# Filler matmuls on the tensor engine's queue across the setup, graph-convolution, attention and LSTM phases

A Trainium2 kernel in raw Bass, reviewed for correctness before it was run.

## The reference

~~~python
import numpy as np
import jax
import jax.numpy as jnp
def _softmax(x, axis=-1):
    return jax.nn.softmax(x, axis=axis)
def _gelu(x):
    return jax.nn.gelu(x, approximate=True)
def _silu(x):
    return jax.nn.silu(x)
def _sigmoid(x):
    return jax.nn.sigmoid(x)
def _layernorm(x, axis=-1, eps=1e-05):
    m = jnp.mean(x, axis=axis, keepdims=True)
    v = jnp.var(x, axis=axis, keepdims=True)
    return (x - m) / jnp.sqrt(v + eps)
def _scatter_add(tgt, idx, src, axis=0):
    return tgt.at[idx].add(src)
def _segment_sum(src, seg, n):
    return jax.ops.segment_sum(src, seg, n)
kernel_name = 'mk_adj_resnorm_d4_adj_r2_0f46ea'
def setup_inputs(seed: int=0):
    np.random.seed(seed)
    _w = jnp.asarray
    def _rec_inputs():
        import jax
        import jax.numpy as jnp
        _gk = jax.random.key(seed)
        x = -0.0003929 + 0.9999 * jax.random.normal(jax.random.fold_in(_gk, 1), (32, 256, 128), jnp.float32)
        _a = jax.random.bernoulli(jax.random.fold_in(_gk, 2), 0.015625, (256, 256))
        _a = jnp.logical_or(_a, jnp.swapaxes(_a, -1, -2))
        _a = jnp.logical_or(_a, jnp.eye(256, dtype=bool))
        _af = _a.astype(jnp.float32)
        _af = _af / jnp.maximum(_af.sum(-1, keepdims=True), 1.0)
        adj = _af
        return (x, adj)
    x, adj = _rec_inputs()
    def _L0_gnn_setup():
        import jax, jax.numpy as jnp
        import numpy as np
        B, N, D = (128, 256, 128)
        def _make_adj(k):
            a = jax.random.uniform(k, (N, N), dtype=jnp.float32)
            mask = (jax.random.uniform(jax.random.fold_in(k, 1), (N, N)) < 4.0 / N).astype(jnp.float32)
            a = a * mask
            return a / (a.sum(axis=1, keepdims=True) + 1e-08)
        key = jax.random.key(seed)
        ks = jax.random.split(key, 8)
        x = jax.random.normal(ks[0], (B, N, D), dtype=jnp.float32)
        adj_in = _make_adj(ks[1])
        adj_out = _make_adj(ks[2])
        bias_in = jax.random.normal(ks[3], (N, D), dtype=jnp.float32) * 0.02
        bias_out = jax.random.normal(ks[4], (N, D), dtype=jnp.float32) * 0.02
        gate_w_in = jax.random.normal(ks[5], (D, 1), dtype=jnp.float32) * 0.02
        gate_b_in = jnp.zeros((N, 1), dtype=jnp.float32)
        gate_w_out = jax.random.normal(ks[6], (D, 1), dtype=jnp.float32) * 0.02
        gate_b_out = jnp.zeros((N, 1), dtype=jnp.float32)
        loop_gate = jax.random.normal(ks[7], (D, 1), dtype=jnp.float32) * 0.02
        return {'x': x, 'adj_in': adj_in, 'adj_out': adj_out, 'bias_in': bias_in, 'bias_out': bias_out, 'gate_w_in': gate_w_in, 'gate_b_in': gate_b_in, 'gate_w_out': gate_w_out, 'gate_b_out': gate_b_out, 'loop_gate': loop_gate}
    _L0_gnn_all = _L0_gnn_setup()
    _L0_gnn_in = {k: v for k, v in _L0_gnn_all.items() if k in ('bias_in', 'bias_out', 'gate_w_in', 'gate_b_in', 'gate_w_out', 'gate_b_out', 'loop_gate')}
    del _L0_gnn_all
    def _L1_gnn_setup():
        import jax, jax.numpy as jnp
        import numpy as np
        EPS = 1e-05
        def _batchnorm(x, gamma, beta):
            mu = jnp.mean(x, axis=0)
            var = jnp.var(x, axis=0)
            return (x - mu) * jax.lax.rsqrt(var + EPS) * gamma + beta
        key = jax.random.key(seed)
        ks = jax.random.split(key, 4)
        b, n, d, h, o = (32, 1024, 128, 256, 128)
        features = jax.random.normal(ks[0], (b, n, d), dtype=jnp.float32)
        A = jax.random.uniform(ks[1], (n, n), dtype=jnp.float32)
        lim1 = float(np.sqrt(6.0 / (d + h)))
        W1 = jax.random.uniform(ks[2], (h, d), minval=-lim1, maxval=lim1, dtype=jnp.float32)
        b1 = jnp.zeros((h,), jnp.float32)
        lim2 = float(np.sqrt(6.0 / (h + o)))
        W2 = jax.random.uniform(ks[3], (o, h), minval=-lim2, maxval=lim2, dtype=jnp.float32)
        b2 = jnp.zeros((o,), jnp.float32)
        g1 = jnp.ones((h,), jnp.float32)
        be1 = jnp.zeros((h,), jnp.float32)
        g2 = jnp.ones((o,), jnp.float32)
        be2 = jnp.zeros((o,), jnp.float32)
        return {'features': features, 'A': A, 'W1': W1, 'b1': b1, 'g1': g1, 'be1': be1, 'W2': W2, 'b2': b2, 'g2': g2, 'be2': be2}
    _L1_gnn_all = _L1_gnn_setup()
    _L1_gnn_in = {k: v for k, v in _L1_gnn_all.items() if k in ('W1', 'b1', 'g1', 'be1', 'W2', 'b2', 'g2', 'be2')}
    del _L1_gnn_all
    def _L2_gnn_setup():
        import jax, jax.numpy as jnp
        import numpy as np
        ALPHA = 0.2
        key = jax.random.key(seed)
        k1, k2, k3, k4 = jax.random.split(key, 4)
        B, N, Fin, Fout = (8, 1024, 128, 128)
        h = jax.random.normal(k1, (B, N, Fin), dtype=jnp.float32)
        adj = jax.random.randint(k2, (N, N), 0, 2).astype(jnp.float32)
        adj = jnp.maximum(adj, jnp.eye(N, dtype=jnp.float32))
        def xavier(k, shape, gain=1.414):
            fan_in, fan_out = (shape[0], shape[1])
            a = gain * np.sqrt(6.0 / (fan_in + fan_out))
            return jax.random.uniform(k, shape, dtype=jnp.float32, minval=-a, maxval=a)
        W = xavier(k3, (Fin, Fout))
        a = xavier(k4, (2 * Fout, 1))
        return {'h': h, 'adj_matrix': adj, 'W': W, 'a': a}
    _L2_gnn_all = _L2_gnn_setup()
    _L2_gnn_in = {k: v for k, v in _L2_gnn_all.items() if k in ('W', 'a')}
    del _L2_gnn_all
    def _L3_gnn_setup():
        import jax, jax.numpy as jnp
        import numpy as np
        B, T, D, H = (64, 1024, 128, 128)
        MAX_SKIP = 4
        def _lstm_last(Wih, Whh, bih, bhh, xs):
            N, _, Hd = xs.shape
            bias = bih + bhh
            def step(carry, x_t):
                h, c = carry
                g = x_t @ Wih.T + h @ Whh.T + bias
                i, f, gg, o = jnp.split(g, 4, axis=-1)
                c = jax.nn.sigmoid(f) * c + jax.nn.sigmoid(i) * jnp.tanh(gg)
                h = jax.nn.sigmoid(o) * jnp.tanh(c)
                return ((h, c), None)
            init = (jnp.zeros((N, Hd), xs.dtype), jnp.zeros((N, Hd), xs.dtype))
            (h_last, _), _ = jax.lax.scan(step, init, jnp.swapaxes(xs, 0, 1))
            return h_last
        key = jax.random.key(seed)
        ks = jax.random.split(key, 8)
        s = 0.05
        x = jax.random.normal(ks[0], (B, T, D), jnp.float32)
        adj = jax.random.uniform(ks[1], (T, T), jnp.float32) / T
        Wg0 = jax.random.normal(ks[2], (D, H), jnp.float32) * s
        bg0 = jnp.zeros((H,), jnp.float32)
        Wg1 = jax.random.normal(ks[3], (H, H), jnp.float32) * s
        bg1 = jnp.zeros((H,), jnp.float32)
        Wih = jax.random.normal(ks[4], (MAX_SKIP, 4 * H, H), jnp.float32) * s
        Whh = jax.random.normal(ks[5], (MAX_SKIP, 4 * H, H), jnp.float32) * s
        bih = jax.random.normal(ks[6], (MAX_SKIP, 4 * H), jnp.float32) * s
        bhh = jax.random.normal(ks[7], (MAX_SKIP, 4 * H), jnp.float32) * s
        return dict(x=x, adj=adj, Wg0=Wg0, bg0=bg0, Wg1=Wg1, bg1=bg1, Wih=Wih, Whh=Whh, bih=bih, bhh=bhh)
    _L3_gnn_all = _L3_gnn_setup()
    _L3_gnn_in = {k: v for k, v in _L3_gnn_all.items() if k in ('Wg0', 'bg0', 'Wg1', 'bg1', 'Wih', 'Whh', 'bih', 'bhh')}
    del _L3_gnn_all
    return {'x': x, 'adj': adj, 'L0_gnn_bias_in': _L0_gnn_in['bias_in'], 'L0_gnn_bias_out': _L0_gnn_in['bias_out'], 'L0_gnn_gate_w_in': _L0_gnn_in['gate_w_in'], 'L0_gnn_gate_b_in': _L0_gnn_in['gate_b_in'], 'L0_gnn_gate_w_out': _L0_gnn_in['gate_w_out'], 'L0_gnn_gate_b_out': _L0_gnn_in['gate_b_out'], 'L0_gnn_loop_gate': _L0_gnn_in['loop_gate'], 'L1_gnn_W1': _L1_gnn_in['W1'], 'L1_gnn_b1': _L1_gnn_in['b1'], 'L1_gnn_g1': _L1_gnn_in['g1'], 'L1_gnn_be1': _L1_gnn_in['be1'], 'L1_gnn_W2': _L1_gnn_in['W2'], 'L1_gnn_b2': _L1_gnn_in['b2'], 'L1_gnn_g2': _L1_gnn_in['g2'], 'L1_gnn_be2': _L1_gnn_in['be2'], 'L2_gnn_W': _L2_gnn_in['W'], 'L2_gnn_a': _L2_gnn_in['a'], 'L3_gnn_Wg0': _L3_gnn_in['Wg0'], 'L3_gnn_bg0': _L3_gnn_in['bg0'], 'L3_gnn_Wg1': _L3_gnn_in['Wg1'], 'L3_gnn_bg1': _L3_gnn_in['bg1'], 'L3_gnn_Wih': _L3_gnn_in['Wih'], 'L3_gnn_Whh': _L3_gnn_in['Whh'], 'L3_gnn_bih': _L3_gnn_in['bih'], 'L3_gnn_bhh': _L3_gnn_in['bhh']}
def reference(x, adj, L0_gnn_bias_in, L0_gnn_bias_out, L0_gnn_gate_w_in, L0_gnn_gate_b_in, L0_gnn_gate_w_out, L0_gnn_gate_b_out, L0_gnn_loop_gate, L1_gnn_W1, L1_gnn_b1, L1_gnn_g1, L1_gnn_be1, L1_gnn_W2, L1_gnn_b2, L1_gnn_g2, L1_gnn_be2, L2_gnn_W, L2_gnn_a, L3_gnn_Wg0, L3_gnn_bg0, L3_gnn_Wg1, L3_gnn_bg1, L3_gnn_Wih, L3_gnn_Whh, L3_gnn_bih, L3_gnn_bhh):
    import jax
    import jax.numpy as jnp
    def _L0_gnn_ref(x, adj_in, adj_out, bias_in, bias_out, gate_w_in, gate_b_in, gate_w_out, gate_b_out, loop_gate):
        import jax, jax.numpy as jnp
        import numpy as np
        B, N, D = (128, 256, 128)
        def _make_adj(k):
            a = jax.random.uniform(k, (N, N), dtype=jnp.float32)
            mask = (jax.random.uniform(jax.random.fold_in(k, 1), (N, N)) < 4.0 / N).astype(jnp.float32)
            a = a * mask
            return a / (a.sum(axis=1, keepdims=True) + 1e-08)
        msg_in = (jnp.einsum('nm,bmd->bnd', adj_in, x) + bias_in) * jax.nn.sigmoid(x @ gate_w_in + gate_b_in)
        msg_out = (jnp.einsum('nm,bmd->bnd', adj_out, x) + bias_out) * jax.nn.sigmoid(x @ gate_w_out + gate_b_out)
        msg_loop = x * jax.nn.sigmoid(x @ loop_gate)
        return jax.nn.relu(msg_in + msg_out + msg_loop)
    def _L1_gnn_ref(features, A, W1, b1, g1, be1, W2, b2, g2, be2):
        import jax, jax.numpy as jnp
        import numpy as np
        EPS = 1e-05
        def _batchnorm(x, gamma, beta):
            mu = jnp.mean(x, axis=0)
            var = jnp.var(x, axis=0)
            return (x - mu) * jax.lax.rsqrt(var + EPS) * gamma + beta
        b, n, d = features.shape
        A_norm = A + jnp.eye(n, dtype=A.dtype)
        deg = jnp.sum(A_norm, axis=0) + jnp.sum(A_norm, axis=1) - jnp.diagonal(A_norm)
        dinv = jax.lax.rsqrt(deg)
        A_hat = A_norm * dinv[:, None] * dinv[None, :]
        agg = jnp.einsum('nm,bmd->bnd', A_hat, features)
        x = agg.reshape(-1, d)
        h = jax.nn.relu(_batchnorm(x @ W1.T + b1, g1, be1))
        out = h @ W2.T + b2
        out = _batchnorm(out, g2, be2)
        return out.reshape(b, n, -1)
    def _L2_gnn_ref(h, adj_matrix, W, a):
        import jax, jax.numpy as jnp
        import numpy as np
        ALPHA = 0.2
        Fout = W.shape[1]
        Wh = jnp.einsum('bnf,fo->bno', h, W)
        a1, a2 = (a[:Fout, 0], a[Fout:, 0])
        s1 = Wh @ a1
        s2 = Wh @ a2
        e = s1[:, :, None] + s2[:, None, :]
        e = jnp.where(e >= 0, e, ALPHA * e)
        e = jnp.where(adj_matrix[None] == 0, -jnp.inf, e)
        attention = jax.nn.softmax(e, axis=-1)
        h_prime = jnp.einsum('bij,bjo->bio', attention, Wh)
        return h_prime
    def _L3_gnn_ref(x, adj, Wg0, bg0, Wg1, bg1, Wih, Whh, bih, bhh):
        import jax, jax.numpy as jnp
        import numpy as np
        B, T, D, H = (64, 1024, 128, 128)
        MAX_SKIP = 4
        def _lstm_last(Wih, Whh, bih, bhh, xs):
            N, _, Hd = xs.shape
            bias = bih + bhh
            def step(carry, x_t):
                h, c = carry
                g = x_t @ Wih.T + h @ Whh.T + bias
                i, f, gg, o = jnp.split(g, 4, axis=-1)
                c = jax.nn.sigmoid(f) * c + jax.nn.sigmoid(i) * jnp.tanh(gg)
                h = jax.nn.sigmoid(o) * jnp.tanh(c)
                return ((h, c), None)
            init = (jnp.zeros((N, Hd), xs.dtype), jnp.zeros((N, Hd), xs.dtype))
            (h_last, _), _ = jax.lax.scan(step, init, jnp.swapaxes(xs, 0, 1))
            return h_last
        h = jax.nn.relu(jnp.einsum('ts,bsh->bth', adj, x @ Wg0 + bg0))
        h = jax.nn.relu(jnp.einsum('ts,bsh->bth', adj, h @ Wg1 + bg1))
        Bv, Tv, Hd = h.shape
        for p in range(1, MAX_SKIP + 1):
            nw = Tv // p
            wins = h[:, :nw * p, :].reshape(Bv * nw, p, Hd)
            last = _lstm_last(Wih[p - 1], Whh[p - 1], bih[p - 1], bhh[p - 1], wins)
            idx = jnp.arange(nw) * p + (p - 1)
            h = h.at[:, idx, :].set(last.reshape(Bv, nw, Hd))
        return h
    x = _layernorm(x + _L0_gnn_ref(x, adj, adj, L0_gnn_bias_in, L0_gnn_bias_out, L0_gnn_gate_w_in, L0_gnn_gate_b_in, L0_gnn_gate_w_out, L0_gnn_gate_b_out, L0_gnn_loop_gate), axis=-1)
    x = _layernorm(x + _L1_gnn_ref(x, adj, L1_gnn_W1, L1_gnn_b1, L1_gnn_g1, L1_gnn_be1, L1_gnn_W2, L1_gnn_b2, L1_gnn_g2, L1_gnn_be2), axis=-1)
    x = _layernorm(x + _L2_gnn_ref(x, adj, L2_gnn_W, L2_gnn_a), axis=-1)
    x = _layernorm(x + _L3_gnn_ref(x, adj, L3_gnn_Wg0, L3_gnn_bg0, L3_gnn_Wg1, L3_gnn_bg1, L3_gnn_Wih, L3_gnn_Whh, L3_gnn_bih, L3_gnn_bhh), axis=-1)
    return x
_drawn_inputs = setup_inputs
def setup_inputs(seed=0):
    import zlib
    import numpy as np
    out = dict(_drawn_inputs(seed))
    spreads = {'L0_gnn_gate_b_in': (0.0, 0.8),
     'L0_gnn_gate_b_out': (0.0, 0.8),
     'L1_gnn_b1': (0.0, 0.8),
     'L1_gnn_g1': (1.0, 0.2),
     'L1_gnn_be1': (0.0, 0.1),
     'L1_gnn_b2': (0.0, 0.8),
     'L1_gnn_g2': (1.0, 0.2),
     'L1_gnn_be2': (0.0, 0.1),
     'L3_gnn_bg0': (0.0, 0.8),
     'L3_gnn_bg1': (0.0, 0.8)}
    factors = {'L0_gnn_bias_in': 8.0,
     'L0_gnn_bias_out': 8.0,
     'L0_gnn_gate_w_in': 4.631,
     'L0_gnn_gate_w_out': 5.154,
     'L0_gnn_loop_gate': 3.483,
     'L3_gnn_Wg0': 8.0,
     'L3_gnn_Wg1': 8.0,
     'L3_gnn_Wih': 7.008,
     'L3_gnn_Whh': 8.0,
     'L3_gnn_bih': 2.851,
     'L3_gnn_bhh': 2.907}
    for name, (base, spread) in spreads.items():
        noise = np.random.default_rng([zlib.crc32(name.encode()), seed]).standard_normal(out[name].shape)
        drawn = base * np.exp(spread * noise) if base else spread * noise
        out[name] = jnp.asarray(drawn.astype(out[name].dtype))
    for name, factor in factors.items():
        out[name] = (out[name] * factor).astype(out[name].dtype)
    return out
~~~

## The kernel before

This version passed the check below.

Parts that the change does not touch are left out, as marked.

~~~python
from collections import namedtuple
from contextlib import ExitStack
import concourse.bass as bass
import numpy as np
from concourse import mybir
from concourse.alu_op_type import AluOpType as ALU
F32 = mybir.dt.float32
ACT = mybir.ActivationFunctionType
AX = mybir.AxisListType
P = 128
BATCH, NODES, FEAT = 32, 256, 128
NC = NODES // P
GB = 4
GROUPS = BATCH // GB
TILES = NC * GB
COLS = GB * NODES
HID = 256
HC = HID // P
BANK = 512
SKIPS = 4
NX = 4
EPS = 1e-5
SLOPE = 0.2
MASKED = -1e30
STEPS = [(1, 0, 0, NODES // 2), (1, 0, NODES // 2, NODES // 2)]
for _p in range(2, SKIPS + 1):
    STEPS += [(_p, _s, 0, NODES // _p) for _s in range(_p)]
NSTEP = len(STEPS)
I, F, G, O = range(4)
def gates_of(k):
    return [I, G, O] if STEPS[k][1] == 0 else [I, G, F, O]
GATE_AT = {}
# ... lines 33 to 35 left out
NGATE = len(GATE_AT)
FORGETS = [sum(STEPS[j][1] > 0 for j in range(k)) for k in range(NSTEP + 1)]
LAST_BEFORE = {p: max(k for k in range(NSTEP) if STEPS[k][0] < p) for p in range(2, SKIPS + 1)}
EARLY = {}
# ... lines 40 to 43 left out
NEARLY = _at
LATER = {}
# ... lines 46 to 50 left out
NLATER = _at
Front = namedtuple("Front", "PA PB AB X2 X2T MS E1 E2 WH Z Z2 kk1 kk2 MX ZM MM EB S4 RD")
def build(nc, x, xt, adj, early_in, later_in, lstm_w, out):
    ctx = ExitStack()
    with ctx:
        def sb(name, shape):
            return ctx.enter_context(nc.sbuf_tensor(name, [P] + shape, F32))
        def sem(name):
            return ctx.enter_context(nc.semaphore(name))
        def reach(eng, s, n):
            if isinstance(n, int) and n <= 0:
                return
            eng.wait_ge(s, n)
        X1 = sb("X1", [GROUPS, TILES * P])
        HB = sb("HB", [HC, GROUPS * COLS])
# ... lines 66 to 68 left out
        HS = late[:, 3, 0:2 * BANK].rearrange("p (k n) -> p k n", k=2)
        ZF = late[:, 3, 2 * BANK:4 * BANK]
        AN = late[:, 0, 0:BANK].rearrange("p (c n) -> p c n", c=NC)
        DGS = late[:, 2, 0:P]
        four = sb("four", [NX, TILES * P])
        XIN = four
        Z2 = four[:, 0]
        OUT = four[:, 2:4]
        one_a = sb("one_a", [COLS])
        one_b = sb("one_b", [COLS])
        AG = S0T = one_b
        one_c = sb("one_c", [COLS])
        U = one_c
        one_d = sb("one_d", [COLS])
        H0T = one_d
        V = [one_d, one_a]
        Z = sb("Z", [TILES * P])
        X2 = sb("X2", [TILES * P])
        Y = sb("Y", [TILES * P])
        V2 = Y
        WH = sb("WH", [TILES, P + 2])
        HT = sb("HT", [2, COLS])
        raw = sb("raw", [8, BANK])
        raw_f = raw[:]
        XT = raw[:].rearrange("p (k r) n -> p k (r n)", k=NX)
        TG = [raw_f[:, q, :] for q in range(4)]
        TC, CA, CF, CELL = (raw_f[:, 4 + q, :] for q in range(4))
        WT = sb("WT", [2, SKIPS * 4, P])
        ident = sb("ident", [P])
        AD = sb("AD", [2, NC, NODES])
        ADJ, ADJT = AD[:, 0], AD[:, 1]
        AHT = sb("AHT", [NC, NODES])
        SUMS = sb("SUMS", [NODES])
        ones = sb("ones", [P])
        NEG = sb("NEG", [NC, NODES])
        early = sb("early", [NEARLY])
# ... lines 105 to 111 left out
        GW = first("GW")
        GBI = first("GBI")
        BIO = first("BIO").rearrange("p (k c d) -> p k c d", k=2, c=NC)
        AR, WTR, W1T, WX = rest("AR"), rest("WTR"), rest("W1T"), rest("WX")
        W2T = rest("W2T").rearrange("p (c d) -> p c d", c=HC)
        WG = rest("WG").rearrange("p (k d) -> p k d", k=2)
        BG1 = rest("BG1")
        WA2 = sb("WA2", [P])
        BL = sb("BL", [SKIPS, 4])
# ... lines 121 to 123 left out
        GZ = sb("GZ", [TILES, 4])
        GT = sb("GT", [TILES, 4])
        GG = [sb(f"GG{k}", [TILES, 4]) for k in range(2)]
        GS = [sb(f"GS{k}", [TILES]) for k in range(2)]
        ST1 = sb("ST1", [HC, GROUPS * 2, 6])
        ST2 = sb("ST2", [GROUPS * 2, 6])
        BN = sb("BN", [8, HC])
        BNM = sb("BNM", [HC, 2])
        STL = [sb(f"STL{k}", [TILES, 6]) for k in range(3)]
        SUM = [sb(f"SUM{k}", [TILES, 2]) for k in range(3)]
        DIF = [sb(f"DIF{k}", [TILES]) for k in range(3)]
        SQD = [sb(f"SQD{k}", [TILES]) for k in range(3)]
        MEAN = [sb(f"MEAN{k}", [TILES]) for k in range(3)]
        VAR = [sb(f"VAR{k}", [TILES]) for k in range(3)]
        RSD = [sb(f"RSD{k}", [TILES]) for k in range(3)]
        OFF = [sb(f"OFF{k}", [TILES]) for k in range(3)]
        MX, ZM, MM, EB, S4, RD = ([sb(f"{n}{k}", [TILES]) for k in range(2)] for n in ("MX", "ZM", "MM", "EB", "S4", "RD"))
        PA = ctx.enter_context(nc.psum_tensor("PA", [P, 2 * BANK], F32))
        PB = ctx.enter_context(nc.psum_tensor("PB", [P, 2 * BANK], F32))
        QQ = ctx.enter_context(nc.psum_tensor("QQ", [P, 4 * BANK], F32))
        Q = [QQ[:, k * BANK:(k + 1) * BANK] for k in range(4)]
        def banks(a, b):
            return [b[:, 0:BANK], b[:, BANK:], a[:, 0:BANK], a[:, BANK:]]
        def tiles(buf, n):
            return buf.rearrange("p (t n) -> p t n", n=n)
        QA, QB = QQ[:, 0:2 * BANK], QQ[:, 2 * BANK:]
        spare = raw[:].rearrange("p k n -> p (k n)")
        flat = four[:].rearrange("p k n -> p (k n)")
        fronts = [
            Front(PA, PB, banks(PA, PB), X2, one_a, MS, E1, E2, WH, Z, Z2, 0, 1, MX[0], ZM[0], MM[0], EB[0], S4[0], RD[0]),
            Front(QA, QB, banks(QA, QB), spare[:, 0:COLS], one_c, tiles(spare[:, COLS:3 * COLS], NODES),
                  tiles(late[:, 3, :], NODES), tiles(HT[:].rearrange("p k n -> p (k n)"), NODES),
# ... lines 156 to 161 left out
        (adj_in, early_ok, later_ok, lstm_in, sent0, sent1,
         ident0, ident_ok, exponent_ok, zero_ok, masks_ok) = (sem(n) for n in (
             "adj_in", "early_ok", "later_ok", "lstm_in", "sent0", "sent1", "ident0", "ident_ok", "exponent_ok", "zero_ok", "masks_ok"))
        x_in = [sem(f"x_in{k}") for k in range(NX)]
        xt_in = [sem(f"xt_in{k}") for k in range(NX)]
        sent = [sent0, sent1]
        setup_pe, setup_dve, setup_step, deg_ok, dinv_ok = (
            sem(n) for n in ("setup_pe", "setup_dve", "setup_step", "deg_ok", "dinv_ok"))
        gate_ps, gate_z, gate_t, gate_g, gate_s = (
            sem(n) for n in ("gate_ps", "gate_z", "gate_t", "gate_g", "gate_s"))
        agg0_ps, loop_ok, bias_a, bias_b, bias_ok, both_ok, mix1, mix3 = (
            sem(n) for n in ("agg0_ps", "loop_ok", "bias_a", "bias_b", "bias_ok", "both_ok", "mix1", "mix3"))
# ... lines 174 to 178 left out
        (yt_ok, y_ps, z1_ok, x2t_ps, x2t_ok, s2_ps, wh_ps, wh_ok, max_ok, s4_ok, eb_a, eb_b, eb_ok, lin_ok, exps_ok,
         e_ok, et_ps, pt_ok, att_ps, rd_ok, z2_ok, sp_ps, sp_ok, y0_ps, y0_ok, h0_ok, y1_ps,
         y1_ok, h1_ps, h1_ok, ht_ps, zf_ok) = (sem(n) for n in (
             "yt_ok", "y_ps", "z1_ok", "x2t_ps", "x2t_ok", "s2_ps", "wh_ps", "wh_ok", "max_ok", "s4_ok", "eb_a",
             "eb_b", "eb_ok", "lin_ok", "exps_ok", "e_ok", "et_ps", "pt_ok", "att_ps", "rd_ok", "z2_ok", "sp_ps",
             "sp_ok", "y0_ps", "y0_ok", "h0_ok", "y1_ps", "y1_ok", "h1_ps", "h1_ok", "ht_ps",
             "zf_ok"))
        g_ps, g_ok, ca_ok, cf_ok, cell_ok, tc_ok, h_ok = (
# ... lines 187 to 196 left out
        ORDER = [(c, b) for c in range(NC) for b in range(GB)]
# ... lines 198 to 207 left out
        def by_batch(buf):
            return buf.rearrange("p (n b) -> p b n", b=GB)
        def pairs(run, first, count):
            assert count % 2 == 0
            return first, count // 2, run
        def upto(n):
            return min(n, GROUPS)
# ... lines 215 to 249 left out
        def _(pool):
# ... lines 251 to 258 left out
            def rstd(k, kk, g):
                pool.wait_ge(ln[k]["var"], g + 1)
                pool.tensor_tensor(RSD[kk][:], VAR[kk][:], pw[:], ALU.pow).then_inc(ln[k]["rstd"], 1)
                if k in (0, 2) or (k == 1 and g < 2):
                    pool.wait_ge(ln[k]["mean"], g + 1)
                    pool.wait_ge(ln[k]["rstd"], g + 1)
# ... lines 265 to 272 left out
                reach(pool, mix1, TILES * (g - 1))
                v = V[g % 2][:].rearrange("p (c b d) -> p c b d", c=NC, b=GB)
                v2 = V2[:].rearrange("p (c b d) -> p c b d", c=NC, b=GB)
                pool.tensor_tensor(v, wide(0), gate(0), ALU.mult).then_inc(bias_a, 1)
                pool.tensor_tensor(v2, wide(1), gate(1), ALU.mult).then_inc(bias_b, 1)
                pool.wait_ge(bias_a, g + 1)
                pool.wait_ge(bias_b, g + 1)
                pool.tensor_tensor(V[g % 2][:], V[g % 2][:], V2[:], ALU.add).then_inc(bias_ok, 1)
            def with_loop(g):
                pool.wait_ge(bias_ok, g + 1)
                pool.wait_ge(loop_ok, TILES * (g + 1))
                pool.tensor_tensor(V[g % 2][:], V[g % 2][:], U[:], ALU.add).then_inc(both_ok, 1)
            pool.wait_ge(early_ok, 16)
            biases(0)
            with_loop(0)
            for g in range(GROUPS):
                if g + 1 < GROUPS:
                    biases(g + 1)
                rstd(0, 0, g)
                if g + 1 < GROUPS:
                    with_loop(g + 1)
            for k in range(2):
                pool.wait_ge(bn_var, k + 1)
                n = HC if k == 0 else 1
                pool.tensor_tensor(BN[:, 1 + 3 * k, 0:n], BN[:, 3 * k, 0:n], pw[:, 0:n], ALU.pow).then_inc(bn_rstd, 1)
            pool.wait_ge(yt_ok, 1)
            def scaled(g):
                if g >= GROUPS:
                    return
                o2 = O2T[:, g * COLS:(g + 1) * COLS]
                pool.tensor_scalar(o2, o2, BN[:, 4, 0:1], BN[:, 5, 0:1], ALU.mult, ALU.add).then_inc(yt_ok, 1)
            def tail(g, par):
                rstd(3, 2, g)
                pool.wait_ge(ln[3]["rstd"], g + 1)
                reach(pool, sent[par], (g - par) * 8)
                for t in range(TILES):
                    pool.tensor_scalar(OUT[:, par, t * P:(t + 1) * P], ZF[:, t * P:(t + 1) * P], MEAN[2][:, t:t + 1],
                                       RSD[2][:, t:t + 1], ALU.add, ALU.mult).then_inc(ln[3]["out"], 1)
            def weights(g):
                f = front(g)
                for b in range(GB):
                    pool.wait_ge(lin_ok, GB * g + b + 1)
                    reach(pool, et_ps, GB * before(g))
                    pool.tensor_tensor(f.E1[:, b:TILES:GB], f.E2[:, b:TILES:GB], f.MS[:, 2 * b:2 * b + 2], ALU.add).then_inc(e_ok, 1)
            def slot(s, par, A, B, L, T):
                if A:
                    rstd(1, 0, s)
                if T:
                    tail(s - 3, 1 - par)
                if A:
                    weights(s)
                    scaled(s + 2)
                    rstd(2, 1, s)
            scaled(1)
            rstd(1, 0, 0)
            rstd(1, 2, 1)
            scaled(2)
            scaled(3)
            weights(0)
            weights(1)
            rstd(2, 1, 0)
            rstd(2, 2, 1)
            slots(slot)
        @block.tensor
        def _(pe):
            def setup():
                pe.wait_ge(ident_ok, 1)
                pe.wait_ge(zero_ok, 2)
                for m in range(NC):
                    pe.matmul(Q[1][:, 0:NODES], ones[:], ADJT[:, m, :], start=(m == 0), stop=(m == NC - 1))
                pe.wait_ge(later_ok, 16)
                pe.matmul(Q[2][:, 0:P + 1], WTR, AR, start=True, stop=True).then_inc(setup_pe, 1)
                pe.wait_ge(setup_dve, 1)
                for c in range(NC):
                    for m in range(NC):
                        mm = pe.transpose(PA[:, m * NODES + c * P:m * NODES + (c + 1) * P], AN[:, c, m * P:(m + 1) * P], ident[:])
                mm.then_inc(setup_pe, 1)
            pe.wait_ge(adj_in, 16)
            def gates(g):
                pe.wait_ge(xt_in[g % NX], 16 * (g // NX + 1))
                if g == 0:
                    pe.wait_ge(early_ok, 16)
                reach(pe, gate_z, g)
                for c, b in ORDER:
                    at = (c * GB + b) * 4
                    mm = pe.matmul(Q[3][:, at:at + 4], turned(XT[:, g % NX], c, b), GW, start=True, stop=True)
                mm.then_inc(gate_ps, 1)
            def neighbours(g):
                pe.wait_ge(x_in[g % NX], 16 * (g // NX + 1))
                reach(pe, mix1, TILES * g)
                for n in range(NC):
                    for m in range(NC):
                        mm = pe.matmul(PB[:, n * BANK:(n + 1) * BANK], ADJT[:, m, n * P:(n + 1) * P],
                                       XIN[:, g % NX, m * BANK:(m + 1) * BANK], start=(m == 0), stop=(m == NC - 1))
                mm.then_inc(agg0_ps, 1)
            def spread(g):
                pe.wait_ge(ln[0]["out"], TILES * (g + 1))
                if g == 0:
                    pe.wait_ge(setup_dve, 2)
                reach(pe, agg1_ok, g)
                for b in range(GB):
                    for m in range(NC):
                        mm = pe.matmul(PA[:, b * NODES:(b + 1) * NODES], tile_of(X1, g, m, b), AHT[:, m, :],
                                       start=(m == 0), stop=(m == NC - 1))
                mm.then_inc(agg1_ps, 1)
            def widen(g):
                pe.wait_ge(agg1_ok, g + 1)
                for r in range(4):
                    q, h = divmod(r, HC)
                    n = 4 * g + r
                    reach(pe, hid_ok, n - 2)
                    pe.matmul(Q[n % 3][:], W1T[:, h * P:(h + 1) * P], AG[:, q * BANK:(q + 1) * BANK],
                              start=True, stop=True).then_inc(hid_ps, 1)
            gates(0)
            pe.wait_ge(adj_in, 16)
            neighbours(0)
            gates(1)
            setup()
            gates(2)
            for g in range(1, GROUPS + 1):
                if g < GROUPS:
                    neighbours(g)
                spread(g - 1)
                if g + 2 < GROUPS:
                    gates(g + 2)
                widen(g - 1)
            pe.wait_ge(hid_ok, 4 * GROUPS)
            def output1(g):
                pe.wait_ge(act_ok, 2 * (g + 1))
                for q in range(2):
                    reach(pe, out2_ok, 2 * (g - 2) + q + 1)
                    for h in range(HC):
                        mm = pe.matmul(Q[2 * (g % 2) + q][:], W2T[:, h, :], HB[:, h, g * COLS + q * BANK:g * COLS + (q + 1) * BANK],
                                       start=(h == 0), stop=(h == HC - 1))
                    mm.then_inc(out2_ps, 1)
            for g in range(GROUPS):
                output1(g)
            def a_residual(g):
                pe.wait_ge(yt_ok, g + 1)
                reach(pe, z2_ok, TILES * before(g))
                for c, b in ORDER:
                    at = g * COLS + b * NODES + c * P
                    mm = pe.transpose(tile(front(g).PA, c, b), O2T[:, at:at + P], ident[:])
                mm.then_inc(y_ps, 1)
            def a_turn(g):
                pe.wait_ge(ln[1]["out"], TILES * (g + 1))
                reach(pe, sp_ok, before(g))
                for c, b in ORDER:
                    mm = pe.transpose(turned(front(g).PA, c, b), tile(front(g).X2, c, b), ident[:])
                mm.then_inc(x2t_ps, 1)
            def a_scores(g):
                pe.wait_ge(x2t_ok, g + 1)
                reach(pe, y0_ok, before(g))
                f = front(g)
                for q in range(2):
                    mm = pe.matmul(f.PB[:, q * BANK:(q + 1) * BANK], WA2[:], f.X2T[:, q * BANK:(q + 1) * BANK],
                                   start=True, stop=True)
                mm.then_inc(s2_ps, 1)
            def a_project(g, c):
                if c:
                    pe.wait_ge(wh_ok, NC * g + c)
                for b in range(GB):
                    mm = pe.matmul(front(g).PA[:, b * NODES:b * NODES + P + 1], turned(front(g).X2T, c, b), WX, start=True, stop=True)
                mm.then_inc(wh_ps, 1)
            def a_turn_e(g):
                f = front(g)
                for b in range(GB):
                    pe.wait_ge(exps_ok, GB * g + b + 1)
                    if b == 0:
                        pe.wait_ge(max_ok, TILES * (g + 1))
                        reach(pe, y1_ok, before(g))
                    if b == 2:
                        pe.wait_ge(wh_ok, NC * (g + 1))
                        reach(pe, h1_ok, before(g))
                    for c in range(NC):
                        for m in range(NC):
                            at = m * NODES + c * P
                            mm = pe.transpose(f.AB[b][:, at:at + P], f.E1[:, c * GB + b, m * P:(m + 1) * P], ident[:])
                    mm.then_inc(et_ps, 1)
            def a_attend(g, batches):
                f = front(g)
                for b in batches:
                    pe.wait_ge(pt_ok, GB * g + b + 1)
                    for c in range(NC):
                        for m in range(NC):
                            mm = pe.matmul(f.AB[b][:, c * NODES:c * NODES + P + 2],
                                           f.MS[:, 2 * b + m, c * P:(c + 1) * P], f.WH[:, m * GB + b, :],
                                           start=(m == 0), stop=(m == NC - 1))
                    mm.then_inc(att_ps, 1)
            def a_spread0(g):
                pe.wait_ge(ln[2]["out"], TILES * (g + 1))
                pe.wait_ge(z1_ok, upto(g + 2))
                for b in range(GB):
                    for m in range(NC):
                        mm = pe.matmul(PA[:, b * NODES:(b + 1) * NODES], tile_of(X1, g, m, b), ADJT[:, m, :],
                                       start=(m == 0), stop=(m == NC - 1))
                mm.then_inc(sp_ps, 1)
            def a_weigh0(g):
                pe.wait_ge(sp_ok, g + 1)
                reach(pe, zf_ok, g - 1)
                for q in range(2):
                    mm = pe.matmul(PB[:, q * BANK:(q + 1) * BANK], WG[:, 0, :], S0T[:, q * BANK:(q + 1) * BANK],
                                   start=True, stop=True)
                mm.then_inc(y0_ps, 1)
            def a_weigh1(g):
                pe.wait_ge(h0_ok, g + 1)
                pe.wait_ge(max_ok, upto(g + 2) * TILES)
                for c, b in ORDER:
                    mm = pe.matmul(tile(PB, c, b), turned(H0T, c, b), WG[:, 1, :], start=True, stop=True)
                mm.then_inc(y1_ps, 1)
            def a_spread1(g):
                pe.wait_ge(y1_ok, g + 1)
                pe.wait_ge(wh_ok, upto(g + 2) * NC)
                for b in range(GB):
                    for m in range(NC):
                        mm = pe.matmul(PA[:, b * NODES:(b + 1) * NODES], tile(Y, m, b), ADJT[:, m, :],
                                       start=(m == 0), stop=(m == NC - 1))
                mm.then_inc(h1_ps, 1)
            def lstm_x(g, par, k):
                p, s, _, nw = STEPS[k]
                if k == 0:
                    pe.wait_ge(h1_ok, g + 1)
                    pe.wait_ge(z2_ok, TILES * 2) if g == 0 else None
                elif s == 0 and p > 1:
                    pe.wait_ge(h_ok, NSTEP * g + LAST_BEFORE[p] + 1)
                for q in gates_of(k):
                    before = max((j for (kk, qq), j in GATE_AT.items() if qq == q and kk < k), default=None)
                    last = max(j for (kk, qq), j in GATE_AT.items() if qq == q)
                    reach(pe, g_ok, NGATE * g + before + 1 if before is not None else NGATE * (g - 1) + last + 1)
                    mm = pe.matmul(steps_view(Q[q], k), WT[:, 0, (p - 1) * 4 + q, :], ht_view(par, k),
                                   start=True, stop=(s == 0))
                    if s == 0:
                        mm.then_inc(g_ps, 1)
            def lstm_h(g, k):
                p, s, _, nw = STEPS[k]
                if s == 0:
                    return
                pe.wait_ge(h_ok, NSTEP * g + k)
                for q in gates_of(k):
                    pe.matmul(Q[q][:, 0:nw * GB], WT[:, 1, (p - 1) * 4 + q, :], HS[:, (k - 1) % 2, 0:nw * GB],
                              start=False, stop=True).then_inc(g_ps, 1)
            def t_turn(g, par):
                pe.wait_ge(h_ok, NSTEP * (g + 1))
                pe.wait_ge(z2_ok, upto(g + 3) * TILES)
                reach(pe, y1_ok, upto(g + 2)) if g + 3 >= GROUPS else None
                for c, b in ORDER:
                    mm = pe.transpose(tile(PB, c, b), by_batch(HT[:, par])[:, b, c * P:(c + 1) * P], ident[:])
                mm.then_inc(ht_ps, 1)
            def slot(s, par, A, B, L, T):
                def x(k):
                    lstm_x(s - 2, par, k) if L else None
                def h(k):
                    lstm_h(s - 2, k) if L else None
                x(0)
                a_residual(s) if A else None
                x(1)
                t_turn(s - 3, 1 - par) if T else None
                a_spread0(s - 1) if B else None
                x(2)
                a_weigh0(s - 1) if B else None
                x(3)
                a_turn(s) if A else None
                h(3)
                if A:
                    a_scores(s)
                    a_project(s, 0)
                x(4)
                a_project(s, 1) if A else None
                x(5)
                h(5)
                x(6)
                a_weigh1(s - 1) if B else None
                h(6)
                a_spread1(s - 1) if B else None
                x(7)
                x(8)
                a_turn_e(s) if A else None
                h(8)
                x(9)
                a_attend(s, range(GB)) if A else None
                h(9)
                x(10)
                h(10)
            pe.wait_ge(bn_ok, 2)
            a_residual(0)
            a_residual(1)
            a_turn(0)
            a_scores(0)
            a_project(0, 0)
            a_turn(1)
            a_project(0, 1)
            a_scores(1)
            a_project(1, 0)
            a_project(1, 1)
            a_turn_e(0)
            a_attend(0, range(GB))
            a_turn_e(1)
            a_spread0(0)
            a_weigh0(0)
            a_attend(1, range(GB))
            a_weigh1(0)
            a_spread1(0)
            pe.wait_ge(lstm_in, 16)
            slots(slot)
        @block.scalar
        def _(act):
            def norm_apply(k, kk, z, to, g):
                act.wait_ge(ln[k]["off"], g + 1)
                for t in range(TILES):
                    act.activation(to[:, t * P:(t + 1) * P], z[:, t * P:(t + 1) * P], ACT.Identity, bias=OFF[kk][:, t:t + 1],
                                   scale=RSD[kk][:, t:t + 1]).then_inc(ln[k]["out"], 1)
            def squash(g):
                act.wait_ge(gate_z, g + 1)
                act.activation(GT[:], GZ[:], ACT.Tanh, scale=0.5).then_inc(gate_t, 1)
            def loops(g):
                act.wait_ge(gate_g, g + 1)
                reach(act, both_ok, g)
                act.wait_ge(x_in[g % NX], 16 * (g // NX + 1))
                for c, b in ORDER:
                    t = c * GB + b
                    act.activation(tile(U, c, b), tile(XIN[:, g % NX], c, b), ACT.Copy,
                                   scale=GG[g % 2][:, t, 2:3]).then_inc(loop_ok, 1)
            def hidden(g):
                act.wait_ge(agg1_ps, g + 1)
                reach(act, hid_ps, 4 * g)
                act.activation(AG[:], PA[:], ACT.Copy).then_inc(agg1_ok, 1)
                for r in range(4):
                    q, h = divmod(r, HC)
                    n = 4 * g + r
                    act.wait_ge(hid_ps, n + 1)
                    act.activation(HB[:, h, g * COLS + q * BANK:g * COLS + (q + 1) * BANK], Q[n % 3][:], ACT.Copy).then_inc(hid_ok, 1)
            squash(0)
            loops(0)
            squash(1)
            for g in range(GROUPS + 1):
                if g + 1 < GROUPS:
                    loops(g + 1)
                if g >= 1:
                    hidden(g - 1)
                norm_apply(0, 0, Z, X1[:, g], g) if g < GROUPS else None
                if g + 2 < GROUPS:
                    squash(g + 2)
            act.wait_ge(bn_ok, 1)
            with act.Fori(0, GROUPS) as g:
                for h in range(HC):
                    v = HB[:, h, bass.ds(g * COLS, COLS)]
                    act.activation(v, v, ACT.Relu, bias=BN[:, 2, h:h + 1], scale=BN[:, 1, h:h + 1]).then_inc(act_ok, 1)
            def a_turned(g):
                act.wait_ge(x2t_ps, g + 1)
                reach(act, wh_ps, NC * before(g))
                act.activation(front(g).X2T[:], front(g).PA[:], ACT.Copy).then_inc(x2t_ok, 1)
            def a_projected(g, c):
                act.wait_ge(wh_ps, NC * g + c + 1)
                reach(act, att_ps, GB * before(g))
                reach(act, eb_ok, before(g))
                act.activation(front(g).WH[:, c * GB:(c + 1) * GB, 0:P + 1],
                               front(g).PA[:].rearrange("p (b n) -> p b n", b=GB)[:, :, 0:P + 1], ACT.Copy).then_inc(wh_ok, 1)
            def a_lin(g, batches):
                act.wait_ge(s4_ok, g + 1)
                act.wait_ge(max_ok, TILES * (g + 1))
                reach(act, e_ok, GB * before(g))
                f = front(g)
                for b in batches:
                    for c in range(NC):
                        t = c * GB + b
                        e = act.activation(f.E2[:, t], f.MS[:, 2 * b + c], ACT.Relu, bias=f.S4[:, t:t + 1], scale=4.0)
                    e.then_inc(lin_ok, 1)
            def a_exps(g, batches):
                act.wait_ge(eb_ok, g + 1)
                f = front(g)
# ... lines 643 to 648 left out
            def a_spread(g):
                act.wait_ge(sp_ps, g + 1)
                reach(act, y0_ps, g)
                act.activation(S0T[:], PA[:], ACT.Copy).then_inc(sp_ok, 1)
            def a_relu(g):
                act.wait_ge(y0_ok, g + 1)
# ... lines 655 to 709 left out
        def _(dve):
            count = [0]
            def done(ins):
                count[0] += 1
                ins.then_inc(setup_step, 1)
                dve.wait_ge(setup_step, count[0])
            def gate_sum(g):
                dve.wait_ge(gate_ps, g + 1)
# ... lines 718 to 720 left out
                dve.tensor_tensor(GZ[:].rearrange("p t q -> p (t q)"), Q[3][:, 0:TILES * 4],
                                  GBI, ALU.add).then_inc(gate_z, 1)
            def gate_out(g):
                dve.wait_ge(gate_t, g + 1)
# ... lines 725 to 728 left out
                dve.tensor_tensor(GS[g % 2][:], GG[g % 2][:, :, 0], GG[g % 2][:, :, 1], ALU.add).then_inc(gate_s, 1)
            dve.memset(WH[:], 1.0).then_inc(zero_ok, 1)
            dve.memset(ones[:], 1.0).then_inc(zero_ok, 1)
            dve.wait_ge(zero_ok, 2)
            gate_sum(0)
            dve.wait_ge(adj_in, 16)
# ... lines 735 to 758 left out
            def setup_late():
# ... lines 760 to 767 left out
                dve.wait_ge(setup_pe, 2)
                done(dve.tensor_scalar(AHT[:, 0, :], PA[:, 0:NODES], dinv[:, 0:1], None, ALU.mult))
                dve.tensor_scalar(AHT[:, 1, :], PA[:, NODES:2 * NODES], dinv[:, 1:2], None, ALU.mult).then_inc(setup_dve, 1)
            def norm_stats(k, kk, z, g):
                for t in range(TILES):
# ... lines 773 to 790 left out
            def mix(g):
# ... lines 792 to 795 left out
                for t in range(TILES):
                    dve.scalar_tensor_tensor(out=Z[:, t * P:(t + 1) * P], in0=PB[:, t * P:(t + 1) * P], scalar=GS[g % 2][:, t:t + 1],
                                             in1=V[g % 2][:, t * P:(t + 1) * P], op0=ALU.mult, op1=ALU.add).then_inc(mix1, 1)
                dve.wait_ge(mix1, TILES * (g + 1))
# ... lines 800 to 803 left out
            def hidden_stats(g):
                for r in range(4):
                    q, h = divmod(r, HC)
                    dve.wait_ge(hid_ok, 4 * g + r + 1)
                    dve.bn_stats(ST1[:, h, g * 2 + q, :], HB[:, h, g * COLS + q * BANK:g * COLS + (q + 1) * BANK]).then_inc(hid_st, 1)
            for g in range(GROUPS):
                if g + 1 < GROUPS:
# ... lines 811 to 840 left out
            for g in range(GROUPS):
                for q in range(2):
                    src = Q[2 * (g % 2) + q]
                    dve.wait_ge(out2_ps, 2 * g + 1 + q)
                    dve.bn_stats(ST2[:, g * 2 + q, :], src[:]).then_inc(out2_st, 1)
                    dve.tensor_copy(O2T[:, g * COLS + q * BANK:g * COLS + (q + 1) * BANK], src[:]).then_inc(out2_ok, 1)
            dve.wait_ge(out2_st, 2 * GROUPS)
            batch_norm(1, [ST2[:].rearrange("p a s -> p (a s)")], 1, col("b2"), col("g2"), col("be2"))
# ... lines 849 to 851 left out
            def a_sum1(g):
                dve.wait_ge(y_ps, g + 1)
                f = front(g)
                dve.tensor_tensor(f.Z[:], f.PA[:], X1[:, g, :], ALU.add).then_inc(z1_ok, 1)
                dve.wait_ge(z1_ok, g + 1)
                norm_stats(1, f.kk1, f.Z, g)
            def a_max(g):
# ... lines 859 to 861 left out
                for b in range(GB):
                    for c in range(NC):
                        t = c * GB + b
                        dve.tensor_tensor_reduce(f.MS[:, 2 * b + c], f.PB[:, b * NODES:(b + 1) * NODES], NEG[:, c], 1.0, -3e38,
                                                 ALU.add, ALU.max, f.MX[:, t:t + 1]).then_inc(max_ok, 1)
            def a_bias(g):
# ... lines 868 to 885 left out
            def a_sum2(g):
                f = front(g)
                for b in range(GB):
# ... lines 889 to 891 left out
                    for c in range(NC):
                        dve.scalar_tensor_tensor(out=tile(f.Z2, c, b), in0=f.AB[b][:, c * NODES:c * NODES + P],
                                                 scalar=f.RD[:, 2 * b + c:2 * b + c + 1], in1=tile(f.X2, c, b),
                                                 op0=ALU.mult, op1=ALU.add).then_inc(z2_ok, 1)
            def a_norm2(g):
                dve.wait_ge(z2_ok, TILES * (g + 1))
                norm_stats(2, front(g).kk2, front(g).Z2, g)
            def a_biased0(g):
                dve.wait_ge(y0_ps, g + 1)
                reach(dve, y1_ps, g)
                dve.scalar_tensor_tensor(out=H0T[:].rearrange("p (b n) -> p b n", b=GB),
                                         in0=SUMS[:].unsqueeze(1).broadcast_to([P, GB, NODES]), scalar=rest("bg0"),
                                         in1=PB[:].rearrange("p (b n) -> p b n", b=GB),
                                         op0=ALU.mult, op1=ALU.add).then_inc(y0_ok, 1)
            def a_biased1(g):
                dve.wait_ge(y1_ps, g + 1)
                reach(dve, h1_ps, g)
                dve.tensor_tensor(Y[:].rearrange("p (t d) -> p t d", d=P), PB[:].rearrange("p (t d) -> p t d", d=P),
                                  BG1.unsqueeze(1).broadcast_to([P, TILES, P]), ALU.add).then_inc(y1_ok, 1)
            def a_hidden(g, par):
                dve.wait_ge(h1_ps, g + 1)
                reach(dve, ht_ps, g - 1)
                dve.tensor_scalar(by_batch(HT[:, par]), PA[:].rearrange("p (b n) -> p b n", b=GB), 0.0, 2.0,
                                  ALU.max, ALU.mult).then_inc(h1_ok, 1)
            def lstm(g, par, k):
                p, s, _, nw = STEPS[k]
# ... lines 918 to 943 left out
            def t_sum(g):
                dve.wait_ge(ht_ps, g + 1)
                reach(dve, ln[3]["out"], TILES * g)
                dve.scalar_tensor_tensor(out=ZF[:], in0=PB[:], scalar=0.5, in1=X1[:, g, :], op0=ALU.mult,
                                         op1=ALU.add).then_inc(zf_ok, 1)
            def t_norm(g):
                dve.wait_ge(zf_ok, g + 1)
                norm_stats(3, 2, ZF, g)
            def slot(s, par, A, B, L, T):
# ... lines 953 to 978 left out
                cell(10)
            dve.memset(front(1).WH[:, :, P + 1:P + 2], 1.0).then_inc(zero_ok, 1)
            a_sum1(0)
            a_sum1(1)
# ... lines 983 to 996 left out
def kernel(x, adj, L0_gnn_bias_in, L0_gnn_bias_out, L0_gnn_gate_w_in, L0_gnn_gate_b_in, L0_gnn_gate_w_out,
# ... lines 998 to 1030 left out
    args = [nc.dram_tensor(k, v.shape, mybir.dt.from_np(v.dtype), kind="ExternalInput").ap() for k, v in arrays.items()]
    args.append(nc.dram_tensor("out_0", (GROUPS, P, TILES * P), F32, kind="ExternalOutput").ap())
# ... lines 1033 to 1037 left out
~~~

## The change

The change keeps the PE array busy while its queue would otherwise sit idle waiting for other engines, so that the activity-gated PE clock stays at full rate for the real matmuls that follow. A helper `spin(bank, count)` issues matmuls of the constant tile `ones` by itself into a PSUM region that holds nothing live. Calls go before the long waits: input load, setup, first and last `spread`, both batch norms, the start of attention, and the LSTM-only tail slots. A few waits are added so that a region is drained before the filler overwrites it.

~~~diff
--- before.py
+++ after.py
@@ -341,13 +341,19 @@
                 for m in range(NC):
                     pe.matmul(Q[1][:, 0:NODES], ones[:], ADJT[:, m, :], start=(m == 0), stop=(m == NC - 1))
                 pe.wait_ge(later_ok, 16)
                 pe.matmul(Q[2][:, 0:P + 1], WTR, AR, start=True, stop=True).then_inc(setup_pe, 1)
+                spin(Q[0][:, 0:P], 12)
                 pe.wait_ge(setup_dve, 1)
                 for c in range(NC):
                     for m in range(NC):
                         mm = pe.transpose(PA[:, m * NODES + c * P:m * NODES + (c + 1) * P], AN[:, c, m * P:(m + 1) * P], ident[:])
                 mm.then_inc(setup_pe, 1)
+            def spin(bank, count):
+                for _ in range(count):
+                    pe.matmul(bank, ones[:], ones[:], start=True, stop=True)
+            pe.wait_ge(zero_ok, 2)
+            spin(Q[0][:, 0:P], 9)
             pe.wait_ge(adj_in, 16)
             def gates(g):
                 pe.wait_ge(xt_in[g % NX], 16 * (g // NX + 1))
                 if g == 0:
@@ -365,8 +371,13 @@
                         mm = pe.matmul(PB[:, n * BANK:(n + 1) * BANK], ADJT[:, m, n * P:(n + 1) * P],
                                        XIN[:, g % NX, m * BANK:(m + 1) * BANK], start=(m == 0), stop=(m == NC - 1))
                 mm.then_inc(agg0_ps, 1)
             def spread(g):
+                if g == 0:
+                    spin(Q[0][:, 0:P], 10)
+                if g == GROUPS - 1:
+                    pe.wait_ge(gate_z, GROUPS)
+                    spin(Q[3][:, 0:P], 13)
                 pe.wait_ge(ln[0]["out"], TILES * (g + 1))
                 if g == 0:
                     pe.wait_ge(setup_dve, 2)
                 reach(pe, agg1_ok, g)
@@ -395,8 +406,9 @@
                 spread(g - 1)
                 if g + 2 < GROUPS:
                     gates(g + 2)
                 widen(g - 1)
+            spin(Q[3][:, BANK - P:], 23)
             pe.wait_ge(hid_ok, 4 * GROUPS)
             def output1(g):
                 pe.wait_ge(act_ok, 2 * (g + 1))
                 for q in range(2):
@@ -511,16 +523,21 @@
                 for q in gates_of(k):
                     pe.matmul(Q[q][:, 0:nw * GB], WT[:, 1, (p - 1) * 4 + q, :], HS[:, (k - 1) % 2, 0:nw * GB],
                               start=False, stop=True).then_inc(g_ps, 1)
             def t_turn(g, par):
+                spin(PA[:, 0:P], 7) if g == GROUPS - 1 else None
                 pe.wait_ge(h_ok, NSTEP * (g + 1))
                 pe.wait_ge(z2_ok, upto(g + 3) * TILES)
                 reach(pe, y1_ok, upto(g + 2)) if g + 3 >= GROUPS else None
                 for c, b in ORDER:
                     mm = pe.transpose(tile(PB, c, b), by_batch(HT[:, par])[:, b, c * P:(c + 1) * P], ident[:])
                 mm.then_inc(ht_ps, 1)
             def slot(s, par, A, B, L, T):
                 def x(k):
+                    if L and not A and ((not B and k in (2, 4, 7)) or (B and k == 4)):
+                        pe.wait_ge(h1_ok, GROUPS) if not B else pe.wait_ge(z2_ok, TILES * GROUPS)
+                        pe.wait_ge(sp_ok, GROUPS)
+                        spin(PA[:, 0:P], 8)
                     lstm_x(s - 2, par, k) if L else None
                 def h(k):
                     lstm_h(s - 2, k) if L else None
                 x(0)
@@ -552,11 +569,13 @@
                 a_attend(s, range(GB)) if A else None
                 h(9)
                 x(10)
                 h(10)
+            spin(PB[:, 0:P], 14)
             pe.wait_ge(bn_ok, 2)
             a_residual(0)
             a_residual(1)
+            spin(PB[:, 0:P], 24)
             a_turn(0)
             a_scores(0)
             a_project(0, 0)
             a_turn(1)
@@ -566,8 +585,10 @@
             a_project(1, 1)
             a_turn_e(0)
             a_attend(0, range(GB))
             a_turn_e(1)
+            pe.wait_ge(z2_ok, TILES)
+            spin(PB[:, 0:P], 10)
             a_spread0(0)
             a_weigh0(0)
             a_attend(1, range(GB))
             a_weigh1(0)
~~~

## The check

The check is the build for the chip, then a run in the instruction-level simulator with its race detector on. The run must end, and the outputs must be finite and agree with the reference within bounds. The ways it can end:

A. it passes
B. a data race: two accesses to the same memory (SBUF, PSUM or DRAM) that nothing orders, a PSUM bank conflict among them
C. a semaphore race: a wait that different increments can meet, or an increment or clear that is not ordered with a wait and can change what the wait sees
D. deadlock or hang: instructions wait on each other for ever, whether the build finds the cycle, the simulator stops, or the run times out
E. NaN or inf turns up in an output or on the way
F. wrong values: finite, but they differ from the reference by more than the check allows
G. a read of memory that was never written or still holds another tile's data, or an access out of bounds
H. the build refuses the kernel: no space, an operand or instruction that the hardware rules do not allow, or a check of the builder such as low-precision accumulation
I. the chip stops the program with an error

## The review, before the run

The filler results are never read. The questions are whether each target bank is dead, whether every earlier reader is ordered before PE, and whether any new wait closes a cycle.

**Operand.** `ones` is a separate `sb("ones", [P])`, filled by the second DVE memset. The first spin follows `pe.wait_ge(zero_ok, 2)`. Both increments come from DVE in order, and the third `zero_ok` increment belongs to the attention phase. The product is [128,128] fp32 with value 128, inside one bank. `spin` is defined before `setup()` is called, so the closure resolves.

**Q[0], counts 9, 12, 10.** Setup uses Q[1], Q[2] and PA; `gates` uses Q[3]. The first real PE use of Q[0] is `widen(0)`, n = 0, after all three spins. ACT reads it only after `hid_ps`. Safe.

**Q[3], counts 13 and 23.** The only reader in this phase is `gate_sum`, columns 0:32.
- `gates(7)` is issued at g = 5, and `spread(7)` runs at g = 8. `pe.wait_ge(gate_z, GROUPS)` therefore covers all eight reads.
- It cannot hang. The next wait, `ln[0]["out"]` ≥ 64, already needs `mix(7)`, which needs gate 7.
- The 23 later matmuls inherit that order. `widen` uses only Q[0..2], and `output1(1)` rewrites Q[3] later on the same queue.

**PB, counts 14 and 24.** The last reader is `mix(7)` on DVE. PE passed `ln[0]["out"]` ≥ 64 in `spread(7)`. That follows from DVE's `wait_ge(mix1, TILES * (g + 1))`, its statistics, Pool's `rstd`, and ACT's `norm_apply`. `a_residual(0)` and `(1)` write PA and QA; PB's next real writer is `a_scores(0)`. Safe.

**PB, count 10, after `a_turn_e(1)`.** This call could easily have hit live data, because front 0's AB[0] and AB[1] are PB.
- `a_turn_e(0)` waits for `max_ok`, and `a_attend(0)` waits for `pt_ok`, so the earlier PB readers are finished.
- The attention sums are read by `a_sum2(0)`, which makes 4 × 2 = 8 increments of `z2_ok`. The new `wait_ge(z2_ok, TILES)` needs exactly 8.
- Group 1 cannot supply them, since `a_attend(1)` comes later on PE.
- The following `a_spread0(0)` waits on `ln[2]["out"]`, which already implies these eight, so no new cycle appears.
- `a_turn_e(1)` writes the QQ banks.

**PA in the tail slots.** `not A and L` selects s = 8 (with B) and s = 9.
- s = 8, k = 4: `a_spread0(7)` wrote PA, and ACT's copy to S0T raises `sp_ok` to 8, already awaited by `a_weigh0(7)`. `z2_ok` ≥ 64 is implied by `ln[2]["out"]`. `a_hidden(6)` is covered by `h1_ok` ≥ 7 in `lstm_x(6, …, 0)`. `a_spread1(7)` rewrites PA afterwards in PE order.
- s = 9, k = 2, 4, 7: `a_hidden(7)` is PA's last reader. `h1_ok` ≥ 8 is awaited explicitly and already by `lstm_x(7, …, 0)`.
- `t_turn(7)` runs in slot 10, after that same wait, so its seven unguarded PA matmuls are ordered.

**Accumulation bits.** The Trainium skill's PSUM page says a starting matmul clears the written-bits of its whole bank over the quadrants it writes. The LSTM groups left open between `lstm_x` and `lstm_h` live in QQ, while these spins use PA. No spin falls inside an open group in its own bank.

**Bank conflicts.** The same page makes the hazard bank × quadrant, so disjoint columns would not help. Every ordering above covers the whole bank.

**Semaphores.** No spin increments anything, so every existing count is unchanged. Every new wait is on a semaphore raised by one engine.

**Least trusted.** `g == GROUPS - 1` in `t_turn` needs a Python integer, and the body of `slots` is not shown. The existing `min(n, GROUPS)`, `g + 3 >= GROUPS` and `if g >= GROUPS: return` already need integers there. A use of PB or Q[0] as scratch in unshown DVE code would also matter, but nothing points to one.

Chances: A 93, B 3, C 1, D 1, E 0.3, F 0.5, G 0.4, H 0.6, I 0.2.

Forecast: A.

## The result

The version passed the check. It also gave the right result on a Trainium2 chip.

## An earlier try

An earlier version of this change failed with a data race:

~~~text
PsumBankConflict: PSUM bank conflict (core 0): DVE READ(QQ) and the earlier PE WRITE(QQ) both use PSUM bank 7, partitions 0-31, and nothing orders them: the earlier instruction is PE instruction #69 and engine DVE is only synchronized with PE instructions through #56. Two engines may not access one 2048-byte PSUM bank within the same 32-partition quadrant at the same time, reads included and whether or not their bytes overlap (here partitions 0-127 on PE and 0-127 on DVE): the bank is one single-ported RAM per partition and the hardware does not arbitrate. On trn2 the NEFF runs to completion and NRT reports TRAINIUM_NC_ERROR_TYPE_PSUM_COLLISION (NRT_EXEC_COMPLETED_WITH_ERR, code 1004), a colliding read can return corrupted data and a colliding Activation or DVE write is mostly dropped; measured for every pairing of a PE write, an Activation read or write and a DVE read or write in one block, clean across quadrants and across banks. Order the two with a semaphore wait, or put them on different banks. (neuron-cc's scheduler fences such pairs, in a pass concourse does not run; Tile serializes the accesses to each PSUM bank.)
[cut]
~~~

From that version to this one:

~~~diff
--- before.py
+++ after.py
@@ -366,20 +366,23 @@
             def neighbours(g):
                 pe.wait_ge(x_in[g % NX], 16 * (g // NX + 1))
                 reach(pe, mix1, TILES * g)
                 for n in range(NC):
                     for m in range(NC):
                         mm = pe.matmul(PB[:, n * BANK:(n + 1) * BANK], ADJT[:, m, n * P:(n + 1) * P],
                                        XIN[:, g % NX, m * BANK:(m + 1) * BANK], start=(m == 0), stop=(m == NC - 1))
                 mm.then_inc(agg0_ps, 1)
             def spread(g):
-                if g in (0, GROUPS - 1):
-                    spin(Q[3][:, BANK - P:], 10 if g == 0 else 13)
+                if g == 0:
+                    spin(Q[0][:, 0:P], 10)
+                if g == GROUPS - 1:
+                    pe.wait_ge(gate_z, GROUPS)
+                    spin(Q[3][:, 0:P], 13)
                 pe.wait_ge(ln[0]["out"], TILES * (g + 1))
                 if g == 0:
                     pe.wait_ge(setup_dve, 2)
                 reach(pe, agg1_ok, g)
                 for b in range(GB):
                     for m in range(NC):
                         mm = pe.matmul(PA[:, b * NODES:(b + 1) * NODES], tile_of(X1, g, m, b), AHT[:, m, :],
                                        start=(m == 0), stop=(m == NC - 1))
                 mm.then_inc(agg1_ps, 1)
~~~

## Which parts matter

Each of these was run through the same check:

- the change without its part at lines 515 to 523 (from `pe.wait_ge(h_ok, NSTEP * (g + 1))`) of the kernel before: passed the check
- the change without its part at lines 559 to 570 (from `a_turn(0)`) of the kernel before: passed the check

## Why

**What the earlier try decides.** The two versions differ only in `spread`. The earlier one ran `spin(Q[3][:, BANK - P:], 10 if g == 0 else 13)` ahead of the `ln[0]["out"]` wait. The tool reported "DVE READ(QQ) and the earlier PE WRITE(QQ) both use PSUM bank 7". PA and PB take banks 0 to 3, so bank 7 is `Q[3]`.

The instruction numbers can be counted, taking each printed matmul or transpose as one instruction. The opening spin is 9, `gates(0)` 8, `neighbours(0)` 4, `gates(1)` 8. `setup` is 2 + 1 + 12 + 4 = 19, and `gates(2)` is 8, ending at #56. `neighbours(1)` is #57 to #60. The ten spins of `spread(0)` are #61 to #70.

So #69 is a filler, and #56 is the matmul whose `gate_ps` increment releases `gate_sum(2)`. That read of columns 0:32 was still pending: `reach(pe, gate_z, g)` inside `gates(2)` covers only the two reads before it. The filler used columns 384:512, and the disjoint columns did not help.

**The repair at the first spread.** `spin(Q[0][:, 0:P], 10)` uses a bank that no printed code reads until `hidden` takes the output of `widen(0)`. `widen(0)` follows on PE and signals through `hid_ps`.

**The last spread and the 23 fillers.** Both use `Q[3]`. `gates(7)` is issued in the trip with g = 5, and `pe.wait_ge(gate_z, GROUPS)` makes PE see the eighth `gate_sum`. The code already carried a weaker-looking order. `squash(7)` waits for `gate_z` on ACT before `norm_apply` of group 6, and `spread(6)` waits for that output. The explicit wait thus appears redundant there. The 23 fillers come later on the same queue.

**PB around the attention start.** The fillers before `bn_ok` and before `a_turn(0)` follow `spread(7)`. Its wait for 64 increments of `ln[0]["out"]` implies `mix(7)`, the last printed reader of PB before them. `a_scores(0)` rewrites PB before anything reads it again.

The filler before `a_spread0(0)` is the riskiest remaining place. Front 0's `AB[0]` is the first bank of PB, which `a_sum2(0)` reads on DVE. `pe.wait_ge(z2_ok, TILES)` counts 4 × 2 = 8 increments, and group 1 cannot supply them because `a_attend(1)` stands later on PE. The filler writes only that first bank, whose printed reads are those of `b = 0`, the first two of the eight increments. Eight is therefore more than this filler needs, while a count below two would leave a read of that bank unordered by this wait (not run). The wait adds no cycle: `a_spread0(0)`, next on PE, already needs `ln[2]["out"]`, which needs the same eight.

**PA in the tail.** In slot 8 the filler comes after `a_weigh0(7)`, which already waited for eight `sp_ok`. In slot 9, `lstm_x(7, …, 0)` has already waited for eight `h1_ok`, so `a_hidden(7)` is done. `t_turn(7)` inherits that in PE order.

**Numerics.** Fillers carry `start=True, stop=True`, and no result is read. The tail fillers write PA while the LSTM's open groups sit in QQ, so they clear no live written-bits.

**What the other runs settle.** Leaving out lines 515 to 523 removes the `t_turn` filler and the tail-slot fillers with their waits. Leaving out lines 559 to 570 removes the 24 fillers and the `z2_ok` wait with its 10. Both passed, so correctness depends on neither group. They do not show that any wait is needed beside its filler, since both went together. No run shows whether the fillers save time.

## On a chip

This version gave the right result on a Trainium2 chip, so values are settled for that run; neither result shows whether the fillers keep the PE clock at full rate. The Trainium skill's TensorE page ties that rate to a free-running activity window, so the gain has to be measured on a chip.

## The review in hindsight

The forecast was right. The deciding steps were the two that counted increments against a particular reader: "`pe.wait_ge(gate_z, GROUPS)` therefore covers all eight reads" for `Q[3]`, and "The new `wait_ge(z2_ok, TILES)` needs exactly 8" for PB. The remark that "disjoint columns would not help" is the rule on which the earlier try failed.

The review was right to pass `Q[0]` as safe. It did not ask why the first and last `spread` use different banks. Had it tried `Q[3]` at the first one, `reach(pe, gate_z, g)` would have shown `gate_sum(2)` still pending there. "Least trusted" went to integer trip counts and unshown scratch use rather than to the choice of bank in `spread`. The redundancy of the last-spread wait, through `squash(7)` on ACT, also went unmentioned.

## What to carry to other kernels

When filler matmuls are added, list for each call the last reader of the whole target bank and find the wait that puts this reader before PE. Unused columns of a live bank are no refuge: the earlier try collided with a DVE read of other columns of the same bank. Check every trip at which the filler runs, because a wait inside an earlier producer may cover only the reads before its own.
